# Start-up of the first layer, the schedule of the first turn, and the split plan for the last unit of a raw-Bass CIN and top-MLP kernel

A Trainium2 kernel in raw Bass, reviewed for correctness before it was run.

## The reference

~~~python
import numpy as np
import jax
import jax.numpy as jnp
def _softmax(x, axis=-1):
    return jax.nn.softmax(x, axis=axis)
def _gelu(x):
    return jax.nn.gelu(x, approximate=True)
def _silu(x):
    return jax.nn.silu(x)
def _sigmoid(x):
    return jax.nn.sigmoid(x)
def _layernorm(x, axis=-1, eps=1e-05):
    m = jnp.mean(x, axis=axis, keepdims=True)
    v = jnp.var(x, axis=axis, keepdims=True)
    return (x - m) / jnp.sqrt(v + eps)
def _scatter_add(tgt, idx, src, axis=0):
    return tgt.at[idx].add(src)
def _segment_sum(src, seg, n):
    return jax.ops.segment_sum(src, seg, n)
kernel_name = 'mk_dlrm_tower_d1_rec_r8_109c0c'
def setup_inputs(seed: int=0):
    np.random.seed(seed)
    _w = jnp.asarray
    def _rec_inputs():
        import jax
        import jax.numpy as jnp
        _tk = jax.random.key(seed)
        dense_ctx = jax.random.normal(jax.random.fold_in(_tk, 190), (512, 16), jnp.float32)
        ids = jnp.stack([jax.random.randint(jax.random.fold_in(_tk, 200 + f), (512,), 0, v, jnp.int32) for f, v in enumerate([125000, 1250, 1250, 1000, 1250, 1000, 125000, 1000, 125000, 1000, 1000, 1000, 1250, 1250, 1250, 1250, 12500, 12500, 1000, 1000, 1250, 1250, 12500, 12500, 1250, 12500, 1250, 1000, 1250, 1000, 1000, 1000])], axis=1)
        tbl_0 = 0.05 * jax.random.normal(jax.random.fold_in(_tk, 500 + 0), (125000, 64), jnp.float32)
        tbl_1 = 0.05 * jax.random.normal(jax.random.fold_in(_tk, 500 + 1), (1250, 64), jnp.float32)
        tbl_2 = 0.05 * jax.random.normal(jax.random.fold_in(_tk, 500 + 2), (1250, 64), jnp.float32)
        tbl_3 = 0.05 * jax.random.normal(jax.random.fold_in(_tk, 500 + 3), (1000, 64), jnp.float32)
        tbl_4 = 0.05 * jax.random.normal(jax.random.fold_in(_tk, 500 + 4), (1250, 64), jnp.float32)
        tbl_5 = 0.05 * jax.random.normal(jax.random.fold_in(_tk, 500 + 5), (1000, 64), jnp.float32)
        tbl_6 = 0.05 * jax.random.normal(jax.random.fold_in(_tk, 500 + 6), (125000, 64), jnp.float32)
        tbl_7 = 0.05 * jax.random.normal(jax.random.fold_in(_tk, 500 + 7), (1000, 64), jnp.float32)
        tbl_8 = 0.05 * jax.random.normal(jax.random.fold_in(_tk, 500 + 8), (125000, 64), jnp.float32)
        tbl_9 = 0.05 * jax.random.normal(jax.random.fold_in(_tk, 500 + 9), (1000, 64), jnp.float32)
        tbl_10 = 0.05 * jax.random.normal(jax.random.fold_in(_tk, 500 + 10), (1000, 64), jnp.float32)
        tbl_11 = 0.05 * jax.random.normal(jax.random.fold_in(_tk, 500 + 11), (1000, 64), jnp.float32)
        tbl_12 = 0.05 * jax.random.normal(jax.random.fold_in(_tk, 500 + 12), (1250, 64), jnp.float32)
        tbl_13 = 0.05 * jax.random.normal(jax.random.fold_in(_tk, 500 + 13), (1250, 64), jnp.float32)
        tbl_14 = 0.05 * jax.random.normal(jax.random.fold_in(_tk, 500 + 14), (1250, 64), jnp.float32)
        tbl_15 = 0.05 * jax.random.normal(jax.random.fold_in(_tk, 500 + 15), (1250, 64), jnp.float32)
        tbl_16 = 0.05 * jax.random.normal(jax.random.fold_in(_tk, 500 + 16), (12500, 64), jnp.float32)
        tbl_17 = 0.05 * jax.random.normal(jax.random.fold_in(_tk, 500 + 17), (12500, 64), jnp.float32)
        tbl_18 = 0.05 * jax.random.normal(jax.random.fold_in(_tk, 500 + 18), (1000, 64), jnp.float32)
        tbl_19 = 0.05 * jax.random.normal(jax.random.fold_in(_tk, 500 + 19), (1000, 64), jnp.float32)
        tbl_20 = 0.05 * jax.random.normal(jax.random.fold_in(_tk, 500 + 20), (1250, 64), jnp.float32)
        tbl_21 = 0.05 * jax.random.normal(jax.random.fold_in(_tk, 500 + 21), (1250, 64), jnp.float32)
        tbl_22 = 0.05 * jax.random.normal(jax.random.fold_in(_tk, 500 + 22), (12500, 64), jnp.float32)
        tbl_23 = 0.05 * jax.random.normal(jax.random.fold_in(_tk, 500 + 23), (12500, 64), jnp.float32)
        tbl_24 = 0.05 * jax.random.normal(jax.random.fold_in(_tk, 500 + 24), (1250, 64), jnp.float32)
        tbl_25 = 0.05 * jax.random.normal(jax.random.fold_in(_tk, 500 + 25), (12500, 64), jnp.float32)
        tbl_26 = 0.05 * jax.random.normal(jax.random.fold_in(_tk, 500 + 26), (1250, 64), jnp.float32)
        tbl_27 = 0.05 * jax.random.normal(jax.random.fold_in(_tk, 500 + 27), (1000, 64), jnp.float32)
        tbl_28 = 0.05 * jax.random.normal(jax.random.fold_in(_tk, 500 + 28), (1250, 64), jnp.float32)
        tbl_29 = 0.05 * jax.random.normal(jax.random.fold_in(_tk, 500 + 29), (1000, 64), jnp.float32)
        tbl_30 = 0.05 * jax.random.normal(jax.random.fold_in(_tk, 500 + 30), (1000, 64), jnp.float32)
        tbl_31 = 0.05 * jax.random.normal(jax.random.fold_in(_tk, 500 + 31), (1000, 64), jnp.float32)
        _rk = jax.random.fold_in(_tk, 7)
        W_top1 = 0.0693375 * jax.random.normal(jax.random.fold_in(_tk, 801), (208, 512), jnp.float32)
        W_top2 = 0.0441942 * jax.random.normal(jax.random.fold_in(_tk, 802), (512, 256), jnp.float32)
        W_top3 = 0.0625 * jax.random.normal(jax.random.fold_in(_tk, 803), (256, 1), jnp.float32)
        b_top1 = jnp.zeros((512,), jnp.float32)
        b_top2 = jnp.zeros((256,), jnp.float32)
        return (dense_ctx, ids, tbl_0, tbl_1, tbl_2, tbl_3, tbl_4, tbl_5, tbl_6, tbl_7, tbl_8, tbl_9, tbl_10, tbl_11, tbl_12, tbl_13, tbl_14, tbl_15, tbl_16, tbl_17, tbl_18, tbl_19, tbl_20, tbl_21, tbl_22, tbl_23, tbl_24, tbl_25, tbl_26, tbl_27, tbl_28, tbl_29, tbl_30, tbl_31, W_top1, b_top1, W_top2, b_top2, W_top3)
    dense_ctx, ids, tbl_0, tbl_1, tbl_2, tbl_3, tbl_4, tbl_5, tbl_6, tbl_7, tbl_8, tbl_9, tbl_10, tbl_11, tbl_12, tbl_13, tbl_14, tbl_15, tbl_16, tbl_17, tbl_18, tbl_19, tbl_20, tbl_21, tbl_22, tbl_23, tbl_24, tbl_25, tbl_26, tbl_27, tbl_28, tbl_29, tbl_30, tbl_31, W_top1, b_top1, W_top2, b_top2, W_top3 = _rec_inputs()
    def _L0_rec_setup():
        import jax, jax.numpy as jnp
        import numpy as np
        F0 = 32
        D = 64
        B = 256
        def _cin_layer(h, h0, W, b):
            Hn = h.shape[1]
            Mn = h0.shape[1]
            Wr = W.reshape(W.shape[0], Hn, Mn)
            x = jnp.einsum('bhd,bmd,ohm->bod', h, h0, Wr) + b[None, :, None]
            return jax.nn.relu(x)
        key = jax.random.key(seed)
        k1, k2, k3 = jax.random.split(key, 3)
        inputs = jax.random.normal(k1, (B, F0, D), dtype=jnp.float32)
        W1 = jax.random.normal(k2, (128, F0 * F0), dtype=jnp.float32) * (1.0 / np.sqrt(F0 * F0))
        b1 = jnp.zeros((128,), dtype=jnp.float32)
        W2 = jax.random.normal(k3, (128, 64 * F0), dtype=jnp.float32) * (1.0 / np.sqrt(64 * F0))
        b2 = jnp.zeros((128,), dtype=jnp.float32)
        return {'inputs': inputs, 'W1': W1, 'b1': b1, 'W2': W2, 'b2': b2}
    _L0_rec_all = _L0_rec_setup()
    _L0_rec_in = {k: v for k, v in _L0_rec_all.items() if k in ('W1', 'b1', 'W2', 'b2')}
    del _L0_rec_all
    return {'dense_ctx': dense_ctx, 'ids': ids, 'tbl_0': tbl_0, 'tbl_1': tbl_1, 'tbl_2': tbl_2, 'tbl_3': tbl_3, 'tbl_4': tbl_4, 'tbl_5': tbl_5, 'tbl_6': tbl_6, 'tbl_7': tbl_7, 'tbl_8': tbl_8, 'tbl_9': tbl_9, 'tbl_10': tbl_10, 'tbl_11': tbl_11, 'tbl_12': tbl_12, 'tbl_13': tbl_13, 'tbl_14': tbl_14, 'tbl_15': tbl_15, 'tbl_16': tbl_16, 'tbl_17': tbl_17, 'tbl_18': tbl_18, 'tbl_19': tbl_19, 'tbl_20': tbl_20, 'tbl_21': tbl_21, 'tbl_22': tbl_22, 'tbl_23': tbl_23, 'tbl_24': tbl_24, 'tbl_25': tbl_25, 'tbl_26': tbl_26, 'tbl_27': tbl_27, 'tbl_28': tbl_28, 'tbl_29': tbl_29, 'tbl_30': tbl_30, 'tbl_31': tbl_31, 'W_top1': W_top1, 'b_top1': b_top1, 'W_top2': W_top2, 'b_top2': b_top2, 'W_top3': W_top3, 'L0_rec_W1': _L0_rec_in['W1'], 'L0_rec_b1': _L0_rec_in['b1'], 'L0_rec_W2': _L0_rec_in['W2'], 'L0_rec_b2': _L0_rec_in['b2']}
def reference(dense_ctx, ids, tbl_0, tbl_1, tbl_2, tbl_3, tbl_4, tbl_5, tbl_6, tbl_7, tbl_8, tbl_9, tbl_10, tbl_11, tbl_12, tbl_13, tbl_14, tbl_15, tbl_16, tbl_17, tbl_18, tbl_19, tbl_20, tbl_21, tbl_22, tbl_23, tbl_24, tbl_25, tbl_26, tbl_27, tbl_28, tbl_29, tbl_30, tbl_31, W_top1, b_top1, W_top2, b_top2, W_top3, L0_rec_W1, L0_rec_b1, L0_rec_W2, L0_rec_b2):
    import jax
    import jax.numpy as jnp
    def _L0_rec_ref(inputs, W1, b1, W2, b2):
        import jax, jax.numpy as jnp
        import numpy as np
        F0 = 32
        D = 64
        B = 256
        def _cin_layer(h, h0, W, b):
            Hn = h.shape[1]
            Mn = h0.shape[1]
            Wr = W.reshape(W.shape[0], Hn, Mn)
            x = jnp.einsum('bhd,bmd,ohm->bod', h, h0, Wr) + b[None, :, None]
            return jax.nn.relu(x)
        h0 = inputs
        x1 = _cin_layer(h0, h0, W1, b1)
        next_hidden = x1[:, :64]
        direct1 = x1[:, 64:]
        direct2 = _cin_layer(next_hidden, h0, W2, b2)
        result = jnp.concatenate([direct1, direct2], axis=1)
        return jnp.sum(result, axis=-1)
    e = jnp.stack([tbl_0[ids[:, 0]], tbl_1[ids[:, 1]], tbl_2[ids[:, 2]], tbl_3[ids[:, 3]], tbl_4[ids[:, 4]], tbl_5[ids[:, 5]], tbl_6[ids[:, 6]], tbl_7[ids[:, 7]], tbl_8[ids[:, 8]], tbl_9[ids[:, 9]], tbl_10[ids[:, 10]], tbl_11[ids[:, 11]], tbl_12[ids[:, 12]], tbl_13[ids[:, 13]], tbl_14[ids[:, 14]], tbl_15[ids[:, 15]], tbl_16[ids[:, 16]], tbl_17[ids[:, 17]], tbl_18[ids[:, 18]], tbl_19[ids[:, 19]], tbl_20[ids[:, 20]], tbl_21[ids[:, 21]], tbl_22[ids[:, 22]], tbl_23[ids[:, 23]], tbl_24[ids[:, 24]], tbl_25[ids[:, 25]], tbl_26[ids[:, 26]], tbl_27[ids[:, 27]], tbl_28[ids[:, 28]], tbl_29[ids[:, 29]], tbl_30[ids[:, 30]], tbl_31[ids[:, 31]]], axis=1)
    z = _L0_rec_ref(e, L0_rec_W1, L0_rec_b1, L0_rec_W2, L0_rec_b2)
    z = z.reshape(z.shape[0], -1)
    h = jnp.concatenate([z, dense_ctx], axis=1)
    h = jnp.maximum(h @ W_top1 + b_top1, 0.0)
    h = jnp.maximum(h @ W_top2 + b_top2, 0.0)
    y = h @ W_top3
    return y
_drawn_inputs = setup_inputs
def setup_inputs(seed=0):
    import zlib
    import numpy as np
    out = dict(_drawn_inputs(seed))
    spreads = {'b_top1': (0.0, 2.0),
     'b_top2': (0.0, 2.0),
     'L0_rec_b1': (0.0, 0.325),
     'L0_rec_b2': (0.0, 0.718)}
    factors = {'tbl_0': 8.0,
     'tbl_1': 8.0,
     'tbl_2': 8.0,
     'tbl_3': 8.0,
     'tbl_4': 8.0,
     'tbl_5': 8.0,
     'tbl_6': 8.0,
     'tbl_7': 8.0,
     'tbl_8': 8.0,
     'tbl_9': 8.0,
     'tbl_10': 8.0,
     'tbl_11': 8.0,
     'tbl_12': 8.0,
     'tbl_13': 8.0,
     'tbl_14': 8.0,
     'tbl_15': 8.0,
     'tbl_16': 8.0,
     'tbl_17': 8.0,
     'tbl_18': 8.0,
     'tbl_19': 8.0,
     'tbl_20': 8.0,
     'tbl_21': 8.0,
     'tbl_22': 8.0,
     'tbl_23': 8.0,
     'tbl_24': 8.0,
     'tbl_25': 8.0,
     'tbl_26': 8.0,
     'tbl_27': 8.0,
     'tbl_28': 8.0,
     'tbl_29': 8.0,
     'tbl_30': 8.0,
     'tbl_31': 8.0,
     'L0_rec_W1': 8.0,
     'L0_rec_W2': 8.0,
     'dense_ctx': 8.0}
    for name, (base, spread) in spreads.items():
        noise = np.random.default_rng([zlib.crc32(name.encode()), seed]).standard_normal(out[name].shape)
        drawn = base * np.exp(spread * noise) if base else spread * noise
        out[name] = jnp.asarray(drawn.astype(out[name].dtype))
    for name, factor in factors.items():
        out[name] = (out[name] * factor).astype(out[name].dtype)
    return out
~~~

## The kernel before

This version passed the check below.

~~~python
from collections import namedtuple
from contextlib import ExitStack
import concourse.bass as bass
from concourse import mybir
ALU = mybir.AluOpType
ACT = mybir.ActivationFunctionType
F32 = mybir.dt.float32
F32R = mybir.dt.float32r
I32 = mybir.dt.int32
P = 128
BANK = 512
B, F, D = 512, 32, 64
NC = 2
N = NC * BANK
UB = N // D
U = B // UB
Q = P // F
NG = UB // Q
T1 = 4
A_ARR, B_ARR = 4, 4
HG, MG = 64 // A_ARR, F // B_ARR
T2 = A_ARR * B_ARR
L1T = 1 + T1
PER = L1T + T2
FAR = "far"
FORM1 = ((0, 1), (FAR,), (2, 3))
MULT1 = (0, 1, 2, FAR, 3)
STEPS = len(FORM1) + T2 // 2
FIRST = tuple(t for tiles in FORM1 for t in tiles)
RING = 8
SPLIT = ((4, 5), (7,), (10, 11), (12, 13))
RESTS = (4, 5, 6, 7)
XF = F // 2
XC = P // (NC * XF)
XK = 3 * XF
GRING = 2
HI = 1 + len(SPLIT)
WARM = (8, 4)
CTX = 16
N1, N2 = 512, 256
HEAD_PARTS = (slice(0, B - 2 * UB), slice(B - 2 * UB, B))
HEAD_LOADS = 6
def build(nc, ids, offs, table, w1a, w1b, w1x, minus, b1, w2, b2, wt1z1, wt1z2, bt1, wt2, bt2, wt3, ctxT, out):
    rows = nc.dram_tensor("rows", (U, 2 * F, N), F32, kind="Internal").ap()
    def fields(offset, dims):
        return bass.AP(rows.tensor, offset * N, [[2 * F * N, U]] + [[s * N, n] for s, n in dims] + [[1, N]])
    rep_src = fields(0, [(0, Q), (1, F)])
    roll_src = [fields(4 * t, [(1, Q), (1, F)]) for t in range(T1)]
    x_src = [[bass.AP(rows.tensor, side * XF * N + c * BANK, [[2 * F * N, U], [0, XC], [N, XF], [1, BANK]])
              for c in range(NC)] for side in range(2)]
    b_src = [fields(MG * j, [(0, HG), (1, MG)]) for j in range(B_ARR)]
    store_dst = [bass.AP(rows.tensor, copy * F * N, [[2 * F * N, U], [NG * D, Q], [N, F], [1, NG * D]]) for copy in range(2)]
    ctx = ExitStack()
    with ctx:
        def sb(name, shape, dt=F32):
            return ctx.enter_context(nc.sbuf_tensor(name, shape, dt))
        def pb(name, shape):
            return ctx.enter_context(nc.psum_tensor(name, shape, F32))
        def sem(name):
            return ctx.enter_context(nc.semaphore(name))
        ids_sb = sb("ids_sb", [P, U * NG], I32)
        offs_sb = sb("offs_sb", [P, 1], I32)
        idx = sb("idx", [P, U * NG], I32)
        idx_now = sb("idx_now", [P, 2, NG], I32)
        gathered = [sb(f"gathered{g}", [P, NG * D]) for g in range(2)]
        rep = sb("rep", [P, N])
        roll = sb("roll", [P, T1, N])
        x_sides = sb("x_sides", [P, 2, BANK])
        hb = sb("hb", [P, B_ARR, N])
        xa = [sb(f"xa{i}", [P, N]) for i in range(A_ARR)]
        x1 = sb("x1", [P, N])
        feat1 = sb("feat1", [P, T1, N])
        feat2 = sb("feat2", [P, RING, N])
        feat_x = sb("feat_x", [P, BANK])
        part_x = sb("part_x", [P, BANK], F32R)
        split_x = sb("split_x", [P, BANK], F32R)
        part = sb("part", [P, GRING, 2, N], F32R)
        rest = sb("rest", [P, GRING, 2, N], F32R)
        w1_sb = sb("w1_sb", [P, T1, P])
        w1b_sb = sb("w1b_sb", [P, T1, P])
        w1x_sb = sb("w1x_sb", [P, 2, P])
        w1x_sum = sb("w1x_sum", [P, P])
        w1x_part = sb("w1x_part", [P, P], F32R)
        w1x_split = sb("w1x_split", [P, P], F32R)
        minus_sb = sb("minus_sb", [P, 2])
        w2_sb = sb("w2_sb", [P, T2, P])
        w2_part = sb("w2_part", [P, T2, P], F32R)
        w2_rest = sb("w2_rest", [P, T2, P], F32R)
        b1_sb, b2_sb = sb("b1_sb", [P, 1]), sb("b2_sb", [P, 1])
        wt1z1_sb, wt1z2_sb = sb("wt1z1_sb", [P, N1]), sb("wt1z2_sb", [P, N1])
        bt1_sb = sb("bt1_sb", [P, N1 // P])
        wt2_sb = sb("wt2_sb", [P, N1 // P, N2])
        bt2_sb = sb("bt2_sb", [P, N2 // P])
        wt3_sb = sb("wt3_sb", [P, N2 // P])
        z1_now, z2_now = sb("z1_now", [P, UB]), sb("z2_now", [P, UB])
        z1, z2 = sb("z1", [P, B]), sb("z2", [P, B])
        t1 = sb("t1", [P, N1 // P, B])
        t2 = sb("t2", [P, N2 // P, B])
        y_sb = sb("y_sb", [1, B])
        x1_ps = pb("x1_ps", [P, N])
        top2_ps = x1_ps[:, 0:N2 // P * B].rearrange("p (n b) -> p n b", b=B)
        x2_ps = pb("x2_ps", [P, N])
        head_ps = pb("head_ps", [P, N1 // P, B])
        y_ps = x2_ps[0:1, 0:B]
        s_ids, s_idx, s_idx_now = sem("s_ids"), sem("s_idx"), sem("s_idx_now")
        s_gather, s_store = [[sem(f"{n}{g}") for g in range(2)] for n in ("s_gather", "s_store")]
        s_store_first = sem("s_store_first")
        s_w1, s_w2, s_bias, s_head = sem("s_w1"), sem("s_w2"), sem("s_bias"), sem("s_head")
        s_ctx = sem("s_ctx")
        s_rep, s_x_sides = sem("s_rep"), sem("s_x_sides")
        s_roll = [sem(f"s_roll{t}") for t in range(T1)]
        s_hb = [sem(f"s_hb{j}") for j in range(B_ARR)]
        s_xa = [sem(f"s_xa{i}") for i in range(A_ARR)]
        s_w1_ready, s_w2_part, s_w2_rest = sem("s_w1_ready"), sem("s_w2_part"), sem("s_w2_rest")
        s_first = sem("s_first")
        s_feat = sem("s_feat")
        s_part = sem("s_part")
        s_rest = sem("s_rest")
        s_tile = sem("s_tile")
        s_x1, s_x2 = sem("s_x1"), sem("s_x2")
        s_z1, s_z2 = sem("s_z1"), sem("s_z2")
        s_top1, s_t1, s_top2, s_t2 = sem("s_top1"), sem("s_t1"), sem("s_top2"), sem("s_t2")
        s_y_ps, s_y, s_out = sem("s_y_ps"), sem("s_y"), sem("s_out")
        def stored(pair, g):
            return (pair + g) * 32
        At = namedtuple("At", "tile step split")
        at_start = At(0, 0, 0)
        def at1(turn):
            return At(turn * PER + L1T, turn * STEPS, turn * HI + 1)
        def at2(turn):
            return At(turn * PER + 2 * L1T, turn * STEPS + len(FORM1), turn * HI + 2)
        end = at1(U - 1)
        block = ctx.enter_context(nc.Block())
        @block.gpsimd
        def _(pool):
            def gather(u, g):
                nc.gpsimd.tensor_copy(idx_now[:, g], idx[:, bass.ds(u * NG, NG)]).then_inc(s_idx_now, 1)
                pool.wait_ge(s_idx_now, u + 1)
                pool.nop(nofuse=True)
                for n in range(NG):
                    pool.indirect_dma_start(
                        gathered[g][:, n * D:(n + 1) * D], None, table,
                        bass.IndirectOffsetOnAxis(ap=idx_now[:, g, n:n + 1], axis=0)).then_inc(s_gather[g], 16)
            def store(pair, g):
                pool.wait_ge(s_gather[g], (pair + 1) * (16 * NG))
                pool.nop(nofuse=True)
                for dst in store_dst:
                    pool.dma_start(dst[pair * 2 + g], gathered[g][:]).then_inc(s_store[g], 16)
            pool.wait_ge(s_ids, 32)
            nc.gpsimd.tensor_tensor(idx[:], ids_sb[:], offs_sb[:].to_broadcast([P, U * NG]), ALU.add).then_inc(s_idx, 1)
            pool.wait_ge(s_idx, 1)
            gather(0, 0)
            gather(1, 1)
            store(0, 1)
            pool.wait_ge(s_store_first, 32)
            gather(2, 0)
            pool.wait_ge(s_store[1], 32)
            gather(3, 1)
            for g in range(2):
                store(1, g)
            with pool.Fori(2, U // 2) as pair:
                for g in range(2):
                    pool.wait_ge(s_store[g], stored(pair - 1, g))
                    gather(pair * 2 + g, g)
                for g in range(2):
                    store(pair, g)
        @block.sync
        def _(sp):
            def load_layer1(unit, pair, g, before=None):
                if before is None:
                    sp.wait_ge(s_store_first, 32)
                    sp.dma_start(rep[:], rep_src[unit]).then_inc(s_rep, 16)
                else:
                    sp.wait_ge(s_store[g], stored(pair, g))
                    sp.nop(nofuse=True)
                for n, tiles in enumerate(FORM1):
                    if before is not None:
                        if before is at_start:
                            sp.wait_ge(s_first, FIRST.index(tiles[-1]) + 1)
                        else:
                            sp.wait_ge(s_feat, before.step + n + 1)
                            sp.nop(nofuse=True)
                        if n == len(FORM1) - 1:
                            sp.dma_start(rep[:], rep_src[unit]).then_inc(s_rep, 16)
                    if tiles == (FAR,):
                        for side in range(2):
                            for c in range(NC):
                                half = slice(c * XC * XF, (c + 1) * XC * XF)
                                sp.dma_start(x_sides[half, side], x_src[side][c][unit]).then_inc(s_x_sides, 16)
                    else:
                        for t in tiles:
                            sp.dma_start(roll[:, t, :], roll_src[t][unit]).then_inc(s_roll[t], 16)
            def load_b(unit, j):
                sp.dma_start(hb[:, j, :], b_src[j][unit]).then_inc(s_hb[j], 16)
            def load_a(i):
                src = x1[i:i + (HG - 1) * MG + 1:MG]
                sp.dma_start(xa[i][:], src.unsqueeze(1).to_broadcast([HG, MG, N])).then_inc(s_xa[i], 16)
            def turn(t, pair=None, g=0):
                if pair is not None:
                    load_layer1(t + 2, pair, g, at1(t))
                step = at2(t).step
                sp.wait_ge(s_x1, t + 2)
                sp.nop(nofuse=True)
                for i in range(A_ARR - 1):
                    sp.wait_ge(s_feat, step + B_ARR // 2 * (i + 1))
                    load_a(i)
                for j in range(B_ARR):
                    if j % 2 == 0:
                        sp.wait_ge(s_feat, step + (T2 - B_ARR + j) // 2 + 1)
                        sp.nop(nofuse=True)
                    load_b(t + 1, j)
                load_a(A_ARR - 1)
            sp.dma_start(ids_sb[:], ids).then_inc(s_ids, 16)
            sp.dma_start(offs_sb[:], offs).then_inc(s_ids, 16)
            sp.dma_start(w1_sb[:], w1a).then_inc(s_w1, 16)
            sp.dma_start(w1b_sb[:], w1b).then_inc(s_w1, 16)
            sp.dma_start(w1x_sb[:], w1x).then_inc(s_w1, 16)
            sp.dma_start(minus_sb[:], minus).then_inc(s_w1, 16)
            sp.dma_start(b1_sb[:], b1).then_inc(s_bias, 16)
            sp.dma_start(b2_sb[:], b2).then_inc(s_bias, 16)
            sp.dma_start(w2_sb[:], w2).then_inc(s_w2, 16)
            sp.wait_ge(s_gather[0], 16 * NG)
            for dst in store_dst:
                sp.dma_start(dst[0], gathered[0][:]).then_inc(s_store_first, 16)
            load_layer1(0, 0, 0)
            load_layer1(1, 0, 1, at_start)
            load_b(0, 0)
            load_b(0, 1)
            sp.wait_ge(s_x1, 1)
            load_a(0)
            load_b(0, 2)
            load_b(0, 3)
            for i in range(1, A_ARR):
                load_a(i)
            for dst, src in ((wt1z1_sb, wt1z1), (wt1z2_sb, wt1z2), (bt1_sb, bt1),
                             (wt2_sb, wt2), (bt2_sb, bt2), (wt3_sb, wt3)):
                sp.dma_start(dst[:], src).then_inc(s_head, 16)
            with sp.Fori(0, U // 2 - 1) as pair:
                for g in range(2):
                    turn(pair * 2 + g, pair + 1, g)
            turn(U - 2)
            sp.wait_ge(s_y, 1)
            sp.dma_start(out.rearrange("b o -> o b"), y_sb[:]).then_inc(s_out, 16)
            sp.wait_ge(s_out, 16)
        @block.vector
        def _(dve):
            def form_rest(dst, value, rounded, group):
                dve.wait_ge(s_part, group + 1)
                nc.vector.tensor_tensor(dst, value, rounded.bitcast(F32), ALU.subtract).then_inc(s_rest, 1)
            def split_rows(dst, value, rounded, column):
                return nc.vector.scalar_tensor_tensor(dst, rounded.bitcast(F32), minus_sb[:, column:column + 1],
                                                      value, ALU.mult, ALU.add)
            def split_x_rows(at):
                dve.wait_ge(s_part, at.split + 1)
                split_rows(split_x[:], feat_x[:], part_x[:], 1).then_inc(s_rest, 1)
            def first_layer1():
                dve.wait_ge(s_rep, 16)
                for t in FIRST:
                    if t == FAR:
                        dve.wait_ge(s_x_sides, 16 * 2 * NC)
                        out, a, b = feat_x[:], x_sides[:, 0], x_sides[:, 1]
                    else:
                        dve.wait_ge(s_roll[t], 16)
                        out, a, b = feat1[:, t, :], rep[:], roll[:, t, :]
                    nc.vector.tensor_tensor(out, a, b, ALU.mult).then_inc(s_first, 1)
                split_x_rows(at_start)
            def layer1(unit, at, before):
                dve.wait_ge(s_rep, (unit + 1) * 16)
                for tiles in FORM1:
                    if tiles == (FAR,):
                        dve.wait_ge(s_x_sides, (unit + 1) * (16 * 2 * NC))
                        dve.wait_ge(s_rest, before.split + 1)
                        out, a, b = feat_x[:], x_sides[:, 0], x_sides[:, 1]
                    else:
                        for t in tiles:
                            dve.wait_ge(s_roll[t], (unit + 1) * 16)
                        dve.wait_ge(s_tile, before.tile + MULT1.index(tiles[-1]) + 1)
                        pair = slice(tiles[0], tiles[0] + 2)
                        out, a, b = feat1[:, pair, :], rep[:].unsqueeze(1).to_broadcast([P, 2, N]), roll[:, pair, :]
                    nc.vector.tensor_tensor(out, a, b, ALU.mult).then_inc(s_feat, 1)
                dve.wait_ge(s_tile, before.tile + MULT1.index(FAR) + 1)
                split_x_rows(at)
            def layer2(unit, at, before=None):
                def rest_of(k):
                    q, n = SPLIT[k][0], len(SPLIT[k])
                    form_rest(rest[:, k % GRING, 0:n, :], feat2[:, q % RING:q % RING + n, :],
                              part[:, k % GRING, 0:n, :], at.split + k)
                for q in range(0, T2, 2):
                    i, j = divmod(q, B_ARR)
                    if j == 0:
                        dve.wait_ge(s_xa[i], (unit + 1) * 16)
                    if i == 0:
                        dve.wait_ge(s_hb[j], (unit + 1) * 16)
                        dve.wait_ge(s_hb[j + 1], (unit + 1) * 16)
                    if q >= RING:
                        dve.wait_ge(s_tile, at.tile + q + 1 - RING + 1)
                    elif before is not None:
                        dve.wait_ge(s_tile, before.tile + T2 + q + 1 - RING + 1)
                    slot = q % RING
                    nc.vector.tensor_tensor(feat2[:, slot:slot + 2, :], xa[i][:].unsqueeze(1).to_broadcast([P, 2, N]),
                                            hb[:, j:j + 2, :], ALU.mult).then_inc(s_feat, 1)
                    for k, after in enumerate(RESTS):
                        if after == q // 2:
                            rest_of(k)
            dve.wait_ge(s_w1, 64)
            nc.vector.tensor_tensor(w1_sb[:], w1_sb[:], w1b_sb[:], ALU.add).then_inc(s_w1_ready, 1)
            nc.vector.tensor_tensor(w1x_sum[:], w1x_sb[:, 0], w1x_sb[:, 1], ALU.add).then_inc(s_w1_ready, 1)
            dve.wait_ge(s_w1_ready, 2)
            nc.vector.tensor_copy(w1x_part[:], w1x_sum[:]).then_inc(s_w1_ready, 1)
            dve.wait_ge(s_w1_ready, 3)
            split_rows(w1x_split[:], w1x_sum[:], w1x_part[:], 0).then_inc(s_w1_ready, 1)
            dve.wait_ge(s_w2, 16)
            nc.vector.tensor_copy(w2_part[:], w2_sb[:]).then_inc(s_w2_part, 1)
            dve.wait_ge(s_w2_part, 1)
            nc.vector.tensor_tensor(w2_rest[:], w2_sb[:], w2_part[:].bitcast(F32), ALU.subtract).then_inc(s_w2_rest, 1)
            first_layer1()
            layer1(1, at1(0), at_start)
            layer2(0, at2(0))
            with dve.Fori(1, U - 1) as t:
                layer1(t + 1, at1(t), at1(t - 1))
                layer2(t, at2(t), at2(t - 1))
            layer2(U - 1, end, at2(U - 2))
            dve.wait_ge(s_y_ps, len(HEAD_PARTS))
            nc.vector.tensor_copy(y_sb[:], y_ps).then_inc(s_y, 1)
        @block.scalar
        def _(act):
            def round_x(at, before=None):
                if before is None:
                    act.wait_ge(s_first, FIRST.index(FAR) + 1)
                else:
                    act.wait_ge(s_feat, at.step + FORM1.index((FAR,)) + 1)
                    act.wait_ge(s_rest, before.split + 1)
                nc.scalar.activation(part_x[:], feat_x[:], ACT.Copy).then_inc(s_part, 1)
            def round_part(k, at, before=None):
                q, n = SPLIT[k][0], len(SPLIT[k])
                act.wait_ge(s_feat, at.step + q // 2 + 1)
                if k >= GRING:
                    act.wait_ge(s_tile, at.tile + SPLIT[k - GRING][-1] + 1)
                elif before is not None:
                    act.wait_ge(s_tile, before.tile + SPLIT[k - GRING][-1] + 1)
                nc.scalar.activation(part[:, k % GRING, 0:n, :], feat2[:, q % RING:q % RING + n, :],
                                     ACT.Copy).then_inc(s_part, 1)
            def relu_sums(samples, src, bias, dst, sums, done):
                for b in samples:
                    last = nc.scalar.activation(dst[:, b * D:(b + 1) * D], src[:, b * D:(b + 1) * D], ACT.Relu,
                                                bias=bias[:], accum_out=sums[:, b:b + 1])
                if UB - 1 in samples:
                    last.then_inc(done, 1)
            def keep(sums, kept, unit, read, done):
                act.wait_ge(read, unit + 1)
                nc.scalar.activation(kept[:, bass.ds(unit * UB, UB)], sums[:], ACT.Copy).then_inc(done, 1)
            def drain1(samples, unit, at, first=False):
                if 0 in samples:
                    act.wait_ge(s_tile, at.tile + L1T)
                    if not first:
                        act.wait_ge(s_z1, unit)
                        for i in range(A_ARR):
                            act.wait_ge(s_xa[i], unit * 16)
                relu_sums(samples, x2_ps if first else x1_ps, b1_sb, x1, z1_now, s_x1)
            def drain2(unit, at, first=False):
                act.wait_ge(s_tile, at.tile + T2)
                if not first:
                    act.wait_ge(s_z2, unit)
                relu_sums(range(UB), x2_ps, b2_sb, x2_ps, z2_now, s_x2)
                keep(z2_now, z2, unit, s_x2, s_z2)
            def turn(t, before1, before2=None):
                round_x(at1(t), before1)
                if before2 is not None:
                    drain2(t - 1, before2)
                cuts = (0, 0, UB // 2, UB) if before2 is None else (0, UB // 2, UB, UB)
                for k in range(len(SPLIT)):
                    if k + 1 < len(cuts):
                        drain1(range(cuts[k], cuts[k + 1]), t + 1, at1(t))
                    round_part(k, at2(t), before2)
                keep(z1_now, z1, t + 1, s_x1, s_z1)
            def relu_top1(h):
                cols = HEAD_PARTS[h]
                for n in range(N1 // P):
                    act.wait_ge(s_top1, h * (N1 // P) + n + 1)
                    nc.scalar.activation(t1[:, n, cols], head_ps[:, n, cols], ACT.Relu,
                                         bias=bt1_sb[:, n:n + 1]).then_inc(s_t1, 1)
            def relu_top2(h):
                cols = HEAD_PARTS[h]
                for n in range(N2 // P):
                    act.wait_ge(s_top2, h * (N2 // P) + n + 1)
                    nc.scalar.activation(t2[:, n, cols], top2_ps[:, n, cols], ACT.Relu,
                                         bias=bt2_sb[:, n:n + 1]).then_inc(s_t2, 1)
            act.wait_ge(s_bias, 32)
            round_x(at_start)
            drain1(range(UB), 0, at_start, first=True)
            keep(z1_now, z1, 0, s_x1, s_z1)
            turn(0, at_start)
            with act.Fori(1, U - 1) as t:
                turn(t, at1(t - 1), at2(t - 1))
            act.wait_ge(s_z1, U)
            act.dma_start(z1[0:(CTX - 1) * MG + 1:MG], ctxT).then_inc(s_ctx, 16)
            drain2(U - 2, at2(U - 2))
            for k in range(len(SPLIT)):
                round_part(k, end, at2(U - 2))
            relu_top1(0)
            drain2(U - 1, end)
            relu_top2(0)
            relu_top1(1)
            relu_top2(1)
        @block.tensor
        def _(pe):
            def chunks(ps, w, x, start, stop):
                for c in range(NC):
                    last = nc.tensor.matmul(ps[:, c * BANK:(c + 1) * BANK], w, x[:, c * BANK:(c + 1) * BANK],
                                            start=start, stop=stop)
                return last
            def chunks_x(ps, start, stop):
                for c in range(NC):
                    held = slice(c * XC * XF, c * XC * XF + XK)
                    last = nc.tensor.matmul(ps[:, c * BANK:(c + 1) * BANK], w1x_split[held], split_x[held],
                                            start=start, stop=stop)
                return last
            def layer1(unit, at, ps):
                for n, t in enumerate(MULT1):
                    first, last = n == 0, n == L1T - 1
                    if t == FAR:
                        pe.wait_ge(s_rest, at.split + 1)
                        chunks_x(ps, first, last).then_inc(s_tile, 1)
                    else:
                        if at is at_start:
                            pe.wait_ge(s_first, FIRST.index(t) + 1)
                        else:
                            step, = [k for k, tiles in enumerate(FORM1) if t in tiles]
                            pe.wait_ge(s_feat, at.step + step + 1)
                        chunks(ps, w1_sb[:, t, :], feat1[:, t, :], first, last).then_inc(s_tile, 1)
            def layer2(unit, at, first=False):
                if not first:
                    pe.wait_ge(s_x2, unit)
                whole = [q for q in range(T2) if not any(q in group for group in SPLIT)]
                for q in range(T2):
                    for k, group in enumerate(SPLIT):
                        if q != group[0]:
                            continue
                        pe.wait_ge(s_part, at.split + k + 1)
                        for n, g in enumerate(group):
                            chunks(x2_ps, w2_part[:, g, :], part[:, k % GRING, n, :], g == 0, False)
                            chunks(x2_ps, w2_rest[:, g, :], part[:, k % GRING, n, :], False, False)
                        pe.wait_ge(s_rest, at.split + k + 1)
                        for n, g in enumerate(group):
                            chunks(x2_ps, w2_part[:, g, :], rest[:, k % GRING, n, :],
                                   False, g == T2 - 1).then_inc(s_tile, 1)
                    if q in whole:
                        pe.wait_ge(s_feat, at.step + q // 2 + 1)
                        chunks(x2_ps, w2_sb[:, q, :], feat2[:, q % RING, :], q == 0, q == T2 - 1).then_inc(s_tile, 1)
            pe.wait_ge(s_w1_ready, 4)
            def stay_warm(products):
                for _ in range(products):
                    nc.tensor.matmul(head_ps[:, 0], w1_sb[:, 0, :], w1_sb[:], start=True, stop=True)
            stay_warm(WARM[0])
            layer1(0, at_start, x2_ps)
            stay_warm(WARM[1])
            layer1(1, at1(0), x1_ps)
            pe.wait_ge(s_w2_rest, 1)
            pe.wait_ge(s_x1, 1)
            layer2(0, at2(0), first=True)
            with pe.Fori(1, U - 1) as t:
                pe.wait_ge(s_x1, t + 1)
                layer1(t + 1, at1(t), x1_ps)
                layer2(t, at2(t))
            def top1(h, units):
                cols = HEAD_PARTS[h]
                pe.wait_ge(s_z2, units)
                for n in range(N1 // P):
                    w = slice(n * P, (n + 1) * P)
                    nc.tensor.matmul(head_ps[:, n, cols], wt1z1_sb[:, w], z1[:, cols], start=True, stop=False)
                    nc.tensor.matmul(head_ps[:, n, cols], wt1z2_sb[:, w], z2[:, cols],
                                     start=False, stop=True).then_inc(s_top1, 1)
            def top2(h):
                cols = HEAD_PARTS[h]
                for n in range(N2 // P):
                    for k in range(N1 // P):
                        if n == 0:
                            pe.wait_ge(s_t1, h * (N1 // P) + k + 1)
                        last = nc.tensor.matmul(top2_ps[:, n, cols], wt2_sb[:, k, n * P:(n + 1) * P],
                                                t1[:, k, cols], start=k == 0, stop=k == N1 // P - 1)
                    last.then_inc(s_top2, 1)
            def top3(h):
                cols = HEAD_PARTS[h]
                for k in range(N2 // P):
                    pe.wait_ge(s_t2, h * (N2 // P) + k + 1)
                    last = nc.tensor.matmul(y_ps[:, cols], wt3_sb[:, k:k + 1], t2[:, k, cols],
                                            start=k == 0, stop=k == N2 // P - 1)
                last.then_inc(s_y_ps, 1)
            pe.wait_ge(s_head, 16 * HEAD_LOADS)
            pe.wait_ge(s_ctx, 16)
            top1(0, U - 2)
            layer2(U - 1, end)
            top2(0)
            top1(1, U)
            top3(0)
            top2(1)
            top3(1)
def kernel(**inputs):
    import numpy as np
    import concourse.bacc as bacc
    from concourse.bass_utils import run_bass_kernel_spmd
    x = {k: np.ascontiguousarray(v) for k, v in inputs.items()}
    tables = [x[f"tbl_{f}"] for f in range(F)]
    starts = np.cumsum([0] + [t.shape[0] for t in tables[:-1]]).astype(np.int32)
    f = np.arange(F)
    order = np.array([(r % MG % 4) * HG + r // MG + (64 if r % MG >= 4 else 0) for r in range(P)])
    w1 = x["L0_rec_W1"].reshape(P, F, F)[order]
    shift = np.arange(Q * T1).reshape(T1, Q)
    to = (f[None, None, :] + shift[:, :, None]) % F
    frm = np.broadcast_to(f, to.shape)
    w1a = w1[:, frm, to].transpose(2, 3, 1, 0).reshape(P, T1, P)
    w1b = w1[:, to, frm].transpose(2, 3, 1, 0).reshape(P, T1, P).copy()
    w1b[:F, 0] = 0.0
    low, high = f[:XF], f[XF:]
    w1x = np.stack([w1[:, low, high].T, w1[:, high, low].T], axis=1)
    copy = np.arange(P) // XF % XC
    w2 = x["L0_rec_W2"].reshape(P, A_ARR, HG, B_ARR, MG).transpose(2, 4, 1, 3, 0).reshape(P, T2, P)
    top1 = x["W_top1"]
    direct = order >= 64
    wt1z1 = np.zeros((P, N1), top1.dtype)
    wt1z1[direct] = top1[order[direct] - 64]
    wt1z1[0:(CTX - 1) * MG + 1:MG] = top1[64 + P:]
    arrays = {
        "ids": x["ids"].reshape(U, Q, NG, F).transpose(1, 3, 0, 2).reshape(P, U * NG),
        "offs": np.tile(starts, Q).reshape(P, 1),
        "table": np.concatenate(tables, axis=0),
        "w1a": w1a, "w1b": w1b, "w1x": np.tile(w1x, (NC * XC, 1, 1)),
        "minus": np.where(copy[:, None] == np.array([1, 2]), -1.0, 0.0).astype(np.float32),
        "b1": x["L0_rec_b1"][order].reshape(P, 1),
        "w2": w2, "b2": x["L0_rec_b2"].reshape(P, 1),
        "wt1z1": wt1z1, "wt1z2": top1[64:64 + P],
        "bt1": x["b_top1"].reshape(N1 // P, P).T,
        "wt2": x["W_top2"].reshape(N1 // P, P, N2).transpose(1, 0, 2),
        "bt2": x["b_top2"].reshape(N2 // P, P).T,
        "wt3": x["W_top3"].reshape(N2 // P, P).T,
        "ctxT": x["dense_ctx"].T,
    }
    nc = bacc.Bacc("TRN2", target_bir_lowering=False, num_devices=1)
    feed, aps = {}, []
    for name, a in arrays.items():
        a = np.ascontiguousarray(a)
        feed["in_" + name] = a
        aps.append(nc.dram_tensor("in_" + name, a.shape, mybir.dt.from_np(a.dtype), kind="ExternalInput").ap())
    aps.append(nc.dram_tensor("out_y", (B, 1), F32, kind="ExternalOutput").ap())
    build(nc, *aps)
    return run_bass_kernel_spmd(nc, [feed], core_ids=[0]).results[0]["out_y"]
~~~

## The change

The version folds the special start-up path into the ordinary one. Unit 0 now forms its layer-1 products in the same paired instructions and on the same semaphore, `s_feat`, as every later unit, so `s_first`, `FIRST` and the warm-up matmuls disappear. The Activation engine uses one order of drains and roundings in every turn. The last unit has no layer-1 work beside it, so it gets its own plan, `LAST_SPLIT` with `LAST_RESTS`, which sends ten of the sixteen layer-2 tiles through the rounded-plus-rest products instead of seven.

~~~diff
--- before.py
+++ after.py
@@ -25,18 +25,18 @@
 FAR = "far"
 FORM1 = ((0, 1), (FAR,), (2, 3))
 MULT1 = (0, 1, 2, FAR, 3)
 STEPS = len(FORM1) + T2 // 2
-FIRST = tuple(t for tiles in FORM1 for t in tiles)
 RING = 8
 SPLIT = ((4, 5), (7,), (10, 11), (12, 13))
 RESTS = (4, 5, 6, 7)
+LAST_SPLIT = ((2, 3), (5,), (7,), (8, 9), (10, 11), (12, 13))
+LAST_RESTS = (2, 3, 4, 5, 6, 7)
 XF = F // 2
 XC = P // (NC * XF)
 XK = 3 * XF
 GRING = 2
 HI = 1 + len(SPLIT)
-WARM = (8, 4)
 CTX = 16
 N1, N2 = 512, 256
 HEAD_PARTS = (slice(0, B - 2 * UB), slice(B - 2 * UB, B))
 HEAD_LOADS = 6
@@ -111,9 +111,8 @@
         s_roll = [sem(f"s_roll{t}") for t in range(T1)]
         s_hb = [sem(f"s_hb{j}") for j in range(B_ARR)]
         s_xa = [sem(f"s_xa{i}") for i in range(A_ARR)]
         s_w1_ready, s_w2_part, s_w2_rest = sem("s_w1_ready"), sem("s_w2_part"), sem("s_w2_rest")
-        s_first = sem("s_first")
         s_feat = sem("s_feat")
         s_part = sem("s_part")
         s_rest = sem("s_rest")
         s_tile = sem("s_tile")
@@ -123,13 +122,13 @@
         s_y_ps, s_y, s_out = sem("s_y_ps"), sem("s_y"), sem("s_out")
         def stored(pair, g):
             return (pair + g) * 32
         At = namedtuple("At", "tile step split")
-        at_start = At(0, 0, 0)
+        start = At(0, 0, 0)
         def at1(turn):
-            return At(turn * PER + L1T, turn * STEPS, turn * HI + 1)
+            return At(turn * PER + L1T, turn * STEPS + len(FORM1), turn * HI + 1)
         def at2(turn):
-            return At(turn * PER + 2 * L1T, turn * STEPS + len(FORM1), turn * HI + 2)
+            return At(turn * PER + 2 * L1T, turn * STEPS + 2 * len(FORM1), turn * HI + 2)
         end = at1(U - 1)
         block = ctx.enter_context(nc.Block())
         @block.gpsimd
         def _(pool):
@@ -174,13 +173,10 @@
                     sp.wait_ge(s_store[g], stored(pair, g))
                     sp.nop(nofuse=True)
                 for n, tiles in enumerate(FORM1):
                     if before is not None:
-                        if before is at_start:
-                            sp.wait_ge(s_first, FIRST.index(tiles[-1]) + 1)
-                        else:
-                            sp.wait_ge(s_feat, before.step + n + 1)
-                            sp.nop(nofuse=True)
+                        sp.wait_ge(s_feat, before.step + n + 1)
+                        sp.nop(nofuse=True)
                         if n == len(FORM1) - 1:
                             sp.dma_start(rep[:], rep_src[unit]).then_inc(s_rep, 16)
                     if tiles == (FAR,):
                         for side in range(2):
@@ -222,11 +218,11 @@
             sp.wait_ge(s_gather[0], 16 * NG)
             for dst in store_dst:
                 sp.dma_start(dst[0], gathered[0][:]).then_inc(s_store_first, 16)
             load_layer1(0, 0, 0)
-            load_layer1(1, 0, 1, at_start)
             load_b(0, 0)
             load_b(0, 1)
+            load_layer1(1, 0, 1, start)
             sp.wait_ge(s_x1, 1)
             load_a(0)
             load_b(0, 2)
             load_b(0, 3)
@@ -249,41 +245,32 @@
                 nc.vector.tensor_tensor(dst, value, rounded.bitcast(F32), ALU.subtract).then_inc(s_rest, 1)
             def split_rows(dst, value, rounded, column):
                 return nc.vector.scalar_tensor_tensor(dst, rounded.bitcast(F32), minus_sb[:, column:column + 1],
                                                       value, ALU.mult, ALU.add)
-            def split_x_rows(at):
-                dve.wait_ge(s_part, at.split + 1)
-                split_rows(split_x[:], feat_x[:], part_x[:], 1).then_inc(s_rest, 1)
-            def first_layer1():
-                dve.wait_ge(s_rep, 16)
-                for t in FIRST:
-                    if t == FAR:
-                        dve.wait_ge(s_x_sides, 16 * 2 * NC)
-                        out, a, b = feat_x[:], x_sides[:, 0], x_sides[:, 1]
-                    else:
-                        dve.wait_ge(s_roll[t], 16)
-                        out, a, b = feat1[:, t, :], rep[:], roll[:, t, :]
-                    nc.vector.tensor_tensor(out, a, b, ALU.mult).then_inc(s_first, 1)
-                split_x_rows(at_start)
-            def layer1(unit, at, before):
+            def layer1(unit, at, before=None):
                 dve.wait_ge(s_rep, (unit + 1) * 16)
-                for tiles in FORM1:
+                for n, tiles in enumerate(FORM1):
                     if tiles == (FAR,):
                         dve.wait_ge(s_x_sides, (unit + 1) * (16 * 2 * NC))
-                        dve.wait_ge(s_rest, before.split + 1)
                         out, a, b = feat_x[:], x_sides[:, 0], x_sides[:, 1]
                     else:
                         for t in tiles:
                             dve.wait_ge(s_roll[t], (unit + 1) * 16)
-                        dve.wait_ge(s_tile, before.tile + MULT1.index(tiles[-1]) + 1)
                         pair = slice(tiles[0], tiles[0] + 2)
                         out, a, b = feat1[:, pair, :], rep[:].unsqueeze(1).to_broadcast([P, 2, N]), roll[:, pair, :]
+                    if before is not None and tiles == (FAR,):
+                        dve.wait_ge(s_rest, before.split + 1)
+                    elif before is not None:
+                        dve.wait_ge(s_tile, before.tile + MULT1.index(tiles[-1]) + 1)
                     nc.vector.tensor_tensor(out, a, b, ALU.mult).then_inc(s_feat, 1)
-                dve.wait_ge(s_tile, before.tile + MULT1.index(FAR) + 1)
-                split_x_rows(at)
-            def layer2(unit, at, before=None):
+                dve.wait_ge(s_feat, at.step + FORM1.index((FAR,)) + 1)
+                dve.wait_ge(s_part, at.split + 1)
+                if before is not None:
+                    dve.wait_ge(s_tile, before.tile + MULT1.index(FAR) + 1)
+                split_rows(split_x[:], feat_x[:], part_x[:], 1).then_inc(s_rest, 1)
+            def layer2(unit, at, before=None, split=SPLIT, rests=RESTS):
                 def rest_of(k):
-                    q, n = SPLIT[k][0], len(SPLIT[k])
+                    q, n = split[k][0], len(split[k])
                     form_rest(rest[:, k % GRING, 0:n, :], feat2[:, q % RING:q % RING + n, :],
                               part[:, k % GRING, 0:n, :], at.split + k)
                 for q in range(0, T2, 2):
                     i, j = divmod(q, B_ARR)
@@ -298,9 +285,9 @@
                         dve.wait_ge(s_tile, before.tile + T2 + q + 1 - RING + 1)
                     slot = q % RING
                     nc.vector.tensor_tensor(feat2[:, slot:slot + 2, :], xa[i][:].unsqueeze(1).to_broadcast([P, 2, N]),
                                             hb[:, j:j + 2, :], ALU.mult).then_inc(s_feat, 1)
-                    for k, after in enumerate(RESTS):
+                    for k, after in enumerate(rests):
                         if after == q // 2:
                             rest_of(k)
             dve.wait_ge(s_w1, 64)
             nc.vector.tensor_tensor(w1_sb[:], w1_sb[:], w1b_sb[:], ALU.add).then_inc(s_w1_ready, 1)
@@ -312,31 +299,29 @@
             dve.wait_ge(s_w2, 16)
             nc.vector.tensor_copy(w2_part[:], w2_sb[:]).then_inc(s_w2_part, 1)
             dve.wait_ge(s_w2_part, 1)
             nc.vector.tensor_tensor(w2_rest[:], w2_sb[:], w2_part[:].bitcast(F32), ALU.subtract).then_inc(s_w2_rest, 1)
-            first_layer1()
-            layer1(1, at1(0), at_start)
+            layer1(0, start)
+            layer1(1, at1(0), start)
             layer2(0, at2(0))
             with dve.Fori(1, U - 1) as t:
                 layer1(t + 1, at1(t), at1(t - 1))
                 layer2(t, at2(t), at2(t - 1))
-            layer2(U - 1, end, at2(U - 2))
+            layer2(U - 1, end, at2(U - 2), LAST_SPLIT, LAST_RESTS)
             dve.wait_ge(s_y_ps, len(HEAD_PARTS))
             nc.vector.tensor_copy(y_sb[:], y_ps).then_inc(s_y, 1)
         @block.scalar
         def _(act):
             def round_x(at, before=None):
-                if before is None:
-                    act.wait_ge(s_first, FIRST.index(FAR) + 1)
-                else:
-                    act.wait_ge(s_feat, at.step + FORM1.index((FAR,)) + 1)
+                act.wait_ge(s_feat, at.step + FORM1.index((FAR,)) + 1)
+                if before is not None:
                     act.wait_ge(s_rest, before.split + 1)
                 nc.scalar.activation(part_x[:], feat_x[:], ACT.Copy).then_inc(s_part, 1)
-            def round_part(k, at, before=None):
-                q, n = SPLIT[k][0], len(SPLIT[k])
+            def round_part(k, at, before=None, split=SPLIT):
+                q, n = split[k][0], len(split[k])
                 act.wait_ge(s_feat, at.step + q // 2 + 1)
                 if k >= GRING:
-                    act.wait_ge(s_tile, at.tile + SPLIT[k - GRING][-1] + 1)
+                    act.wait_ge(s_tile, at.tile + split[k - GRING][-1] + 1)
                 elif before is not None:
                     act.wait_ge(s_tile, before.tile + SPLIT[k - GRING][-1] + 1)
                 nc.scalar.activation(part[:, k % GRING, 0:n, :], feat2[:, q % RING:q % RING + n, :],
                                      ACT.Copy).then_inc(s_part, 1)
@@ -366,12 +351,12 @@
             def turn(t, before1, before2=None):
                 round_x(at1(t), before1)
                 if before2 is not None:
                     drain2(t - 1, before2)
-                cuts = (0, 0, UB // 2, UB) if before2 is None else (0, UB // 2, UB, UB)
-                for k in range(len(SPLIT)):
-                    if k + 1 < len(cuts):
-                        drain1(range(cuts[k], cuts[k + 1]), t + 1, at1(t))
+                drain1(range(8), t + 1, at1(t))
+                round_part(0, at2(t), before2)
+                drain1(range(8, UB), t + 1, at1(t))
+                for k in range(1, len(SPLIT)):
                     round_part(k, at2(t), before2)
                 keep(z1_now, z1, t + 1, s_x1, s_z1)
             def relu_top1(h):
                 cols = HEAD_PARTS[h]
@@ -385,19 +370,19 @@
                     act.wait_ge(s_top2, h * (N2 // P) + n + 1)
                     nc.scalar.activation(t2[:, n, cols], top2_ps[:, n, cols], ACT.Relu,
                                          bias=bt2_sb[:, n:n + 1]).then_inc(s_t2, 1)
             act.wait_ge(s_bias, 32)
-            round_x(at_start)
-            drain1(range(UB), 0, at_start, first=True)
+            round_x(start)
+            drain1(range(UB), 0, start, first=True)
             keep(z1_now, z1, 0, s_x1, s_z1)
-            turn(0, at_start)
+            turn(0, start)
             with act.Fori(1, U - 1) as t:
                 turn(t, at1(t - 1), at2(t - 1))
             act.wait_ge(s_z1, U)
             act.dma_start(z1[0:(CTX - 1) * MG + 1:MG], ctxT).then_inc(s_ctx, 16)
             drain2(U - 2, at2(U - 2))
-            for k in range(len(SPLIT)):
-                round_part(k, end, at2(U - 2))
+            for k in range(len(LAST_SPLIT)):
+                round_part(k, end, at2(U - 2), LAST_SPLIT)
             relu_top1(0)
             drain2(U - 1, end)
             relu_top2(0)
             relu_top1(1)
@@ -416,25 +401,22 @@
                                             start=start, stop=stop)
                 return last
             def layer1(unit, at, ps):
                 for n, t in enumerate(MULT1):
-                    first, last = n == 0, n == L1T - 1
+                    start, stop = n == 0, n == L1T - 1
                     if t == FAR:
                         pe.wait_ge(s_rest, at.split + 1)
-                        chunks_x(ps, first, last).then_inc(s_tile, 1)
+                        chunks_x(ps, start, stop).then_inc(s_tile, 1)
                     else:
-                        if at is at_start:
-                            pe.wait_ge(s_first, FIRST.index(t) + 1)
-                        else:
-                            step, = [k for k, tiles in enumerate(FORM1) if t in tiles]
-                            pe.wait_ge(s_feat, at.step + step + 1)
-                        chunks(ps, w1_sb[:, t, :], feat1[:, t, :], first, last).then_inc(s_tile, 1)
-            def layer2(unit, at, first=False):
+                        step, = [k for k, tiles in enumerate(FORM1) if t in tiles]
+                        pe.wait_ge(s_feat, at.step + step + 1)
+                        chunks(ps, w1_sb[:, t, :], feat1[:, t, :], start, stop).then_inc(s_tile, 1)
+            def layer2(unit, at, first=False, split=SPLIT):
                 if not first:
                     pe.wait_ge(s_x2, unit)
-                whole = [q for q in range(T2) if not any(q in group for group in SPLIT)]
+                whole = [q for q in range(T2) if not any(q in group for group in split)]
                 for q in range(T2):
-                    for k, group in enumerate(SPLIT):
+                    for k, group in enumerate(split):
                         if q != group[0]:
                             continue
                         pe.wait_ge(s_part, at.split + k + 1)
                         for n, g in enumerate(group):
@@ -447,14 +429,9 @@
                     if q in whole:
                         pe.wait_ge(s_feat, at.step + q // 2 + 1)
                         chunks(x2_ps, w2_sb[:, q, :], feat2[:, q % RING, :], q == 0, q == T2 - 1).then_inc(s_tile, 1)
             pe.wait_ge(s_w1_ready, 4)
-            def stay_warm(products):
-                for _ in range(products):
-                    nc.tensor.matmul(head_ps[:, 0], w1_sb[:, 0, :], w1_sb[:], start=True, stop=True)
-            stay_warm(WARM[0])
-            layer1(0, at_start, x2_ps)
-            stay_warm(WARM[1])
+            layer1(0, start, x2_ps)
             layer1(1, at1(0), x1_ps)
             pe.wait_ge(s_w2_rest, 1)
             pe.wait_ge(s_x1, 1)
             layer2(0, at2(0), first=True)
@@ -488,9 +465,9 @@
                 last.then_inc(s_y_ps, 1)
             pe.wait_ge(s_head, 16 * HEAD_LOADS)
             pe.wait_ge(s_ctx, 16)
             top1(0, U - 2)
-            layer2(U - 1, end)
+            layer2(U - 1, end, split=LAST_SPLIT)
             top2(0)
             top1(1, U)
             top3(0)
             top2(1)
~~~

## The check

The check is the build for the chip, then a run in the instruction-level simulator with its race detector on. The run must end, and the outputs must be finite and agree with the reference within bounds. The ways it can end:

A. it passes
B. a data race: two accesses to the same memory (SBUF, PSUM or DRAM) that nothing orders, a PSUM bank conflict among them
C. a semaphore race: a wait that different increments can meet, or an increment or clear that is not ordered with a wait and can change what the wait sees
D. deadlock or hang: instructions wait on each other for ever, whether the build finds the cycle, the simulator stops, or the run times out
E. NaN or inf turns up in an output or on the way
F. wrong values: finite, but they differ from the reference by more than the check allows
G. a read of memory that was never written or still holds another tile's data, or an access out of bounds
H. the build refuses the kernel: no space, an operand or instruction that the hardware rules do not allow, or a check of the builder such as low-precision accumulation
I. the chip stops the program with an error

## The review, before the run

**Counts on `s_feat`.** Only the Vector engine increments it.
- Unit 0 gives 1..3, unit 1 gives 4..6 and layer 2 of unit 0 gives 7..14. Layer 1 of unit 2 gives 15..17.
- `at1(0).step` is 3, `at2(0).step` is 6, `at1(1).step` is 14 and `at2(1).step` is 17, so all match.
- The last turn has `end.step` = 31*11+3 = 344, which equals `at2(30).step` 336 plus 8.
- Sync, Activation and PE all take their bases from these helpers, so the shift by `len(FORM1)` reaches every waiter.

**Unit 0 to unit 1 reuse.**
- The reload of `roll` 0 and 1 waits for `s_feat` 1, `x_sides` for 2, and `rep` with `roll` 2 and 3 for 3. Each is the last reader of its buffer.
- `feat1` is rewritten after `s_tile` 2 and 5.
- `feat_x` is rewritten after `s_rest` 1, by which time the Activation read is also done through `s_part`.
- `split_x` is rewritten after `s_tile` 4, which is FAR in `MULT1`.
- Moving `load_b(0, 0)` and `load_b(0, 1)` earlier is safe, since `load_layer1(0, 0, 0)` has already waited for `s_store_first` 32.

**Same-engine reads.** The Trainium skill's VectorE page says program order alone does not make a read after a write safe. `split_rows` now waits for FAR's own increment, `at.step + 2`, as well as `s_part`. `form_rest` is ordered through Activation, which waited on `s_feat`.

**Activation in turn 0.** `drain1(range(8), ...)` now precedes `round_part(0)`.
- It needs `s_tile` 10, `s_z1` 1 and each `s_xa` at 16.
- PE runs `layer1(1)` before `layer2(0)`, and Sync issues all four `load_a` after `s_x1` 1. Nothing waits back on `round_part(0)`, so there is no cycle.
- For t >= 1 the old cuts (0, 8, 16, 16) gave exactly the new order.

**Last unit: the least trusted place.** `s_part` and `s_rest` start at `end.split` = 156, directly after 152..155 of unit 30. The six groups take slots 0,1,0,1,0,1.
- Groups 0 and 1 must wait for the previous unit's old plan. `before.tile + SPLIT[k - GRING][-1] + 1` still uses `SPLIT`, giving tiles 11 and 13, the last users of slots 0 and 1.
- Later groups use the new plan and wait for tiles 3, 5, 7 and 9.
- `rest` has no wait of its own against PE, but `s_part` for group k implies that PE finished group k-2.

Deadlock check of the last unit:
- Vector q=8 needs tile 1, which is whole.
- q=10 needs tile 3, so rest 0, formed after q=4.
- q=12 needs tile 5, so rest 1, formed after q=6.
- q=14 needs tile 7, so rest 2, formed after q=8.
- Activation group 3 needs tile 5, group 4 tile 7, and group 5 tile 9, so rest 3, formed after q=10. Rests 3, 4 and 5 follow q=10, 12 and 14. Every edge points backwards.

Ring slots are sound: (8,9) reads 0..1, (10,11) reads 2..3 and (12,13) reads 4..5. No group wraps or exceeds two tiles.

**PE.**
- The whole tiles are 0, 1, 4, 6, 14 and 15, so tile 0 starts and tile 15 stops the accumulation.
- Sixteen ordered `s_tile` increments remain.
- `x2_ps` is guarded by `s_x2` 31.
- Dropping the warm-up writes to `head_ps` loses nothing, because `top1` opens each bank with `start=True`.

**Names.** `start` is reassigned only inside PE's nested `layer1`, so `layer1(0, start, x2_ps)` still sees the tuple. No reference to `FIRST`, `at_start`, `WARM` or `s_first` is left. Default plans keep the other units unchanged.

**Numerics.** `w2_part` and `w2_rest` cover all sixteen tiles. Three more split tiles in one unit use the same three-product form that passed before. Only rest times rest is dropped.

**Build.** The only new loop expression on Vector is the `s_feat` wait; other engines already form it.

**Head.** The waits for `top1`, `top2`, `top3` and `s_z2` are unchanged.

Chances: A 92%, B 2%, C 1%, D 2%, E 0.3%, F 1%, G 0.5%, H 1%, I 0.2%.
Forecast: A.

## The result

The version passed the check.

## Why

The change has two main parts that could break: the renumbering of `s_feat`, and a second split plan that applies to one unit only. With U = 32, both come out exactly, and the pass agrees.

**Renumbering.** Unit 0 now raises `s_feat` three times, so every base had to move by three.
- `at1` and `at2` both gained `len(FORM1)`, and every engine that waits on `s_feat` takes its bases after unit 0 from them.
- Layer 2 of unit 0 ends at 6 + 8 = 14, which is `at1(1).step`. Layer 2 of unit 30 ends at 336 + 8 = 344, which is `end.step`.
- Shifting only `at1` would have let the waits based on `at2` pass three steps early, so PE and Activation could read `feat2` before it was formed (not run).

**Reuse between units 0 and 1.** The reloads wait on `sp.wait_ge(s_feat, before.step + n + 1)` with base 0.
- `rep` is reloaded only at the third step, after its last reader.
- Vector rewrites `feat1` after `before.tile + MULT1.index(tiles[-1]) + 1`, that is tile counts 2 and 5.
- It rewrites `feat_x` after `s_rest` 1 and `split_x` after tile count 4.

**Activation in turn 0.** `drain1(range(8), t + 1, at1(t))` now comes before `round_part(0, ...)`. It waits for tile count 10, `s_z1` 1 and each `s_xa` at 16.
- PE issues `layer1(1, ...)` before `layer2(0, ...)`.
- Sync issues all four `load_a` calls after `s_x1` 1 with no later wait in front of them.
- Nothing the drain needs therefore stands behind `round_part(0)`. In the later turns the issue order is the old one.

**The last unit's counters.** `end.split` is 156, directly after 152..155 of unit 30. The six groups raise `s_part` and `s_rest` to 162, and nothing counts from there. `HI` still holds `len(SPLIT)`, so the longer plan is sound only in the last unit. Used in an earlier unit, it would have left later split bases two short (not run).

**The last unit's buffers.** Slots of `part` alternate 0 and 1.
- From group 2 on, Activation waits on `split[k - GRING][-1] + 1`. PE raises that tile count only after its rest product, so all readers of the old slot are done.
- `rest` needs no wait of its own, because `form_rest` waits for `s_part`, which already carries that edge.

**The last unit's progress.** In Vector's loop, the ring wait of a step stands before that step's product, and `rest_of` stands after it.
- Step q = 10 waits for tile 3, which needs rest 0, formed after q = 4.
- Steps 12 and 14 need rests 1 and 2, formed after q = 6 and q = 8.
- Had every entry of `LAST_RESTS` been 5 or more, the wait at q = 10 would have stood before every rest, PE could not have finished tile 3, and the kernel would have hung (not run). Had only the first entry been 5, `rest_of(1)` after q = 6 would have raised `s_rest` in place of `rest_of(0)`, and PE would have read slot 0 of `rest` before it was formed (not run).

**One plan on three engines.** Vector, Activation and PE all receive `LAST_SPLIT`. If PE had kept `SPLIT`, it could have multiplied weights of tiles 4 and 5 by the rounded parts of tiles 2 and 3 (not run).

**Numerics.** `w2_part` and `w2_rest` cover all sixteen tiles, and the plan has ten split tiles instead of seven. Tile 0 still opens the accumulation and tile 15 still closes it.

The pass does not show the error margin, nor whether either part saves time.

## On a chip

The pass leaves open the chip's speed: the Trainium skill's TensorE page says the array runs at half clock until about 4 µs of sustained work, and the code no longer issues its warm-up matmuls, so the first products may run slower without changing their results. How the chip rounds to `float32r` in the newly split tiles 2, 3, 8 and 9 is also open; nothing shown tests that.

## The review in hindsight

The forecast was right. Two steps decided it. One was counting `s_feat` across the seams, 14 into turn 1 and 344 into the last unit. The other was walking the last unit's ring waits against `LAST_RESTS`, with every rest formed on Vector before the wait that depends on it.

Two remarks carry less weight than they seem to. The review stresses that groups 0 and 1 of the last unit must look back through `SPLIT`. The two plans end in the same groups, (10, 11) and (12, 13), so looking back through `LAST_SPLIT` would have given the same tile counts.

It also presents the new `s_feat` wait before `split_rows` as closing a same-engine read. That edge already existed: `round_x` waits for the same step on Activation before it raises `s_part`, and Vector waits for `s_part`. Neither remark is false.

The review did not say that `HI` confines the longer plan to the last unit, although its counts of 152..155 and 156 rest on that.

## What to carry to other kernels

When a special first trip is folded into the ordinary path, recompute every semaphore base and check the seams with numbers: end of the first trip against start of the second, and end of the loop against the epilogue. When one trip gets its own plan, check that every engine that uses the plan receives it, that its extra increments have no later waiter counting from the old length, and that each buffer slot looks back to the plan that last used it. Then walk the in-order engine's waits in code order, to see that none depends, directly or through another engine, on work that the same engine issues after it.
